# A change to a kernel

A Trainium2 kernel in raw Bass. Each change is traced through the code before it is run; then its result is given, and at the end why.

## The inputs

From the reference program:

~~~python
kernel_name = 'mk_xattn_ffn_d1_seqx_r8_581a45'
~~~

The reference program's inputs, by name, type and shape:

~~~text
x: float32 [16, 128, 256]
ctx_2048: float32 [16, 128, 256]
L0_xattn_theta_w: float32 [64, 128]
L0_xattn_theta_b: float32 [64]
L0_xattn_phi_w: float32 [64, 128]
L0_xattn_phi_b: float32 [64]
L0_xattn_g_w: float32 [64, 128]
L0_xattn_g_b: float32 [64]
L0_xattn_ln_gamma: float32 [64, 256]
L0_xattn_ln_beta: float32 [64, 256]
L0_xattn_out_w: float32 [128, 64]
L0_xattn_out_b: float32 [128]
L0_ffn_Wg: float32 [16, 256]
L0_ffn_W1: float32 [16, 176, 256]
L0_ffn_W3: float32 [16, 176, 256]
L0_ffn_W2: float32 [16, 256, 176]
L0_ffn_Ws1: float32 [352, 256]
L0_ffn_Ws3: float32 [352, 256]
L0_ffn_Ws2: float32 [256, 352]
~~~

## The kernel

This version passes the check below. Parts that the changes do not touch are left out, as marked.

~~~python
from contextlib import ExitStack
import numpy as np
import concourse.bass as bass
from concourse import mybir
ALU = mybir.AluOpType
ACT = mybir.ActivationFunctionType
AX = mybir.AxisListType
F32 = mybir.dt.float32
F16 = mybir.dt.float16
I32 = mybir.dt.int32
U32 = mybir.dt.uint32
P = 128
B = 16
T = 256
L = 64
NE = 16
# ... lines 17 to 21 left out
TOPK = 4
EPS = 1e-5
WS = 64.0
REGION = B * P + P
NT = (B * P * TOPK + NE * (P - 1)) // P + 1
NT += -NT % 8
SLOTS = NE * REGION
UP1 = 2 * NF
# ... lines 30 to 42 stand in the diff
NCOLS = _at
# ... lines 44 to 50 stand in the diff
        def sem(name):
            return stack.enter_context(nc.semaphore(name))
        def span(at, n):
            return slice(at, at + n) if isinstance(at, int) else bass.ds(at, n)
        def wait(eng, s, n):
            if not isinstance(n, int) or n > 0:
                eng.wait_ge(s, n)
# ... lines 58 to 62 left out
        def c(name, rows=P):
            a, b = COLS[name]
            return par[0:rows, a:b]
        small_at = COLS["thw"][0]
        def small(name, part, rows=P):
            a, b = COLS[name]
            return small16[0:rows, part, a - small_at:b - small_at]
# ... lines 70 to 73 left out
        xT_all = sb("xT_all", [P, B * 4 * P], F16)
# ... lines 75 to 100 left out
        hr16 = sb("hr16", [L + 1, 2, 2, T], F16)
# ... lines 102 to 106 left out
        Q = 4
# ... lines 108 to 117 left out
        grank = sb("grank", [P, Q * NG])
        gsel = sb("gsel", [P, Q * NG])
        gsub = sb("gsub", [P, Q * NG])
        masked = sb("masked", [P, Q * NE])
# ... lines 122 to 128 stand in the diff
        pad_rows = sb("pad_rows", [P, ROW32])
        slot = sb("slot", [P, Q * NE])
        onek = sb("onek", [P, Q * TOPK * NE])
        slot_f = sb("slot_f", [P, B * TOPK])
        slot_k = sb("slot_k", [P, B * TOPK], U32)
# ... lines 134 to 140 left out
        row_i = sb("row_i", [1, NT], I32)
        exp_e = sb("exp_e", [1, NT], I32)
        exp_i = sb("exp_i", [1, NT], I32)
        silu = sb("silu", [P, 2, NF])
        hid = sb("hid", [P, 2, NF])
        hh = sb("hh", [P, 2, 2 * NF], F16)
        hT = sb("hT", [FC, 2, 4 * P], F16)
        m = NT * NE
# ... lines 149 to 171 stand in the diff
        ctx_in_s = [sem("ctx_in0"), sem("ctx_in1")]
        par_in, wst_in0, wst_in1 = sem("par_in"), sem("wst_in0"), sem("wst_in1")
        x_in = [sem(f"x_in{i}") for i in range(4)]
        wst_in = [wst_in0, wst_in1]
        names = ("stat_done aggr_done r1_eps r1_done small_hi small_lo base_set xn_ready xhi_ready xlo_ready "
                 "chi_ready clo_ready hrlo_ready xc_ready th_mm ph_mm thph_ready g_mm g_ready s_mm max_ready "
                 "p_ready pt_mm pt_ready rs_ready t_mm tx_ready ts_done ta_done tmv_ready st_mm gmv_done vneg_ready "
                 "v_done trs_ready hc_done hpre_ready ht_mm hr_ready o_mm xr_ready st2_done mv2_ready v2_done "
# ... lines 180 to 188 stand in the diff
        FFN = "xt_mm xt_ready up_mm silu_ready h_ready hhi_ready hlo_ready ht_mm hT_ready dn_mm y_ready".split()
        SH = {n: sem(f"sh_{n}") for n in FFN}
        EX = {n: sem(f"ex_{n}") for n in FFN}
        LAG = {"xg_in": 0, "xt_ready": 1, "hlo_ready": 3, "hT_ready": 3}
        RS = {n: [sem(f"ex_{n}{m}") for m in range(RING)] for n in LAG}
        def ring_count(name, t, rel=None):
            if isinstance(t, int):
# ... lines 196 to 202 stand in the diff
        POOL_LAG = 13
        AFTER_COUNT = 6
        R1_WAITS = {0: 1, 4: 2, 7: 4}
        def pipeline(eng, step, shared_step, between=None):
            between = between or (lambda stage, n: None)
            for s in range(FIRST):
                step(s, s % 4)
                between("A", s)
            with eng.Fori(FIRST, B - 3, 4) as i:
                for v in range(4):
                    step(i + v, v)
            for s in range(B, STEPS):
                step(s, s % 4)
# ... lines 216 to 219 left out
            with eng.Fori(S_LOOP, B) as b:
# ... lines 221 to 224 left out
        def tile(s, v, lag, part, count=B):
            if not isinstance(s, int) or 0 <= s - lag < count:
                part(s - lag, (v - lag) % 4)
        def group(s, v, lag, part):
# ... lines 229 to 245 stand in the diff
            return not isinstance(n, int) or 0 <= n - lag < 2 * B
        U, H, Y = [TP, GP], [SP_, PT], [TS, HO]
        X16 = [b.bitcast(F16)[:, 0:4 * P] for b in (XB, LB)]
        H16 = [h.bitcast(F16)[0:FC, 0:4 * P] for h in H]
        block = stack.enter_context(nc.Block())
        @block.sync
        def _(sp):
# ... lines 253 to 256 left out
            sp.dma_start(x3[:, 0:4, :], xv[:, 0:4, :]).then_inc(x_in[0], 16)
            sp.dma_start(par[:, :], params).then_inc(par_in, 16)
            sp.dma_start(c3[:, 0:4, :], cv[:, 0:4, :]).then_inc(ctx_in_s[0], 16)
            sp.dma_start(hal[:, :], halves).then_inc(par_in, 16)
            for n in range(1, 4):
                sp.dma_start(x3[:, 4 * n:4 * n + 4, :], xv[:, 4 * n:4 * n + 4, :]).then_inc(x_in[n], 16)
                if n == 1:
                    sp.dma_start(c3[:, 4:B, :], cv[:, 4:B, :]).then_inc(ctx_in_s[1], 16)
            def load_weights(e, j):
                wait(sp, S["wl_ready"], e - 1)
                sp.dma_start(wst13[:, j, :], w13_in[span(e, 1), :, :].rearrange("a p f -> (a p) f")).then_inc(wst_in[j], 16)
                sp.dma_start(wst2[:, j, :], w2_in[span(e, 1), :, :].rearrange("a p f -> (a p) f")).then_inc(wst_in[j], 16)
            for e in range(2):
                load_weights(e, e)
            with sp.Fori(2, NU - 1, 2) as e:
# ... lines 272 to 280 stand in the diff
                n = sp.value_load(cnt_i[0:1, span(e, 1)], min_val=0, max_val=TOKENS)
                sp.dma_start(scatter_rows[bass.ds(e * REGION + n, P), :], pad_rows[:, :]).then_inc(S["tails_in"], 16)
            sp.wait_ge(S["tails_in"], 16 * (NE + 1))
            sp.wait_ge(S["scattered"], 16 * B * TOPK)
            sp.wait_ge(S["table_ready"], 1)
            def load_tile(t, v):
                if not isinstance(t, int) or t >= RING:
                    sp.wait_ge(RS["xt_ready"][v], ring_count("xt_ready", t - RING, v))
                r = sp.value_load(row_i[0:1, span(t, 1)], min_val=0, max_val=SLOTS)
                sp.dma_start(xg32[:, v, :], scatter_rows[bass.ds(r, P), :]).then_inc(RS["xg_in"][v], 16)
            for t in range(RING):
                load_tile(t, t)
# ... lines 293 to 305 stand in the diff
                             x_all[:, CB * n * T:CB * (n + 1) * T].rearrange("p (b t) -> p b t", t=T)).then_inc(S["out_written"], 16)
            sp.wait_ge(S["out_written"], 16 * B // CB)
        @block.scalar
        def _(act):
            A = nc.scalar.activation
            act.wait_ge(par_in, 32)
            def weights_high(s, u):
                j = u % 2
                act.wait_ge(wst_in[j], 16 * s + 32 - 16 * j)
                A(w[:, span(s * WU, 2 * UP1)], wst13[:, j, :], ACT.Copy, scale=WS)
                A(w[0:FC, span(s * WU + W13, 2 * T)], wst2[:, j, :], ACT.Copy, scale=WS).then_inc(S["wh_ready"], 1)
            def theta_phi(b, u):
# ... lines 318 to 320 left out
                wait(act, S["s_mm"], b - 1)
                A(th[:, j, :], TP[0:L, 0:T], ACT.Identity, bias=c("thb", L), scale=1 / WS)
                A(ph[:, j, :], TP[0:L, T:2 * T], ACT.Identity, bias=c("phb", L), scale=1 / WS).then_inc(S["thph_ready"], 1)
            def exps(b, u):
                j = u % 2
                act.wait_ge(S["max_ready"], b + 1)
                wait(act, S["pt_mm"], b - 1)
                wait(act, S["rs_ready"], b - 1)
# ... lines 329 to 332 left out
            def copy_pT(b, u):
                j = u % 2
                act.wait_ge(S["pt_mm"], b + 1)
                wait(act, S["t_mm"], b - 1)
                A(pT[:, j, :], PT, ACT.Copy).then_inc(S["pt_ready"], 1)
            def relu(b, u):
                j = u % 2
                act.wait_ge(S["ht_mm"], b + 1)
                wait(act, S["o_mm"], b - 1)
                A(hr16[0:L, j, 0, :], HO[0:L, 0:T], ACT.Relu).then_inc(S["hr_ready"], 1)
            def high(b, u):
                j = u % 2
                act.wait_ge(S["xn2_ready"], b + 1)
                A(rows_all[:, span(b * ROW, T)], xn2[:, j, :], ACT.Copy).then_inc(S["hi_ready"], 1)
            def normalised_high(b, u):
                act.wait_ge(S["xn_ready"], b + 1)
                wait(act, S["g_mm"], b - 1)
                wait(act, S["ph_mm"], b - 1)
                A(xn16[:, u % 2, 0, :], xn[:, u % 2, :], ACT.Copy).then_inc(S["xhi_ready"], 1)
            def context_high(b, u):
                if isinstance(b, int) and b in (0, 4):
                    act.wait_ge(ctx_in_s[b // 4], 16)
                wait(act, S["th_mm"], b - 1)
                A(ctx16[:, u % 2, 0, :], ctx_all[:, span(b * T, T)], ACT.Copy).then_inc(S["chi_ready"], 1)
            def copy_xT(b, u):
                act.wait_ge(S["xt_mm"], b + 1)
                A(xT_all[:, span(b * 4 * P, 4 * P)], XB16, ACT.Copy).then_inc(S["xt_ready"], 1)
            def route_exp(b0):
                act.wait_ge(S["route_z"], b0 + 4)
                A(qe[:, :], qz[:, :], ACT.Exp).then_inc(S["route_e"], 4)
            def step(s, v):
                tile(s, v, 2, exps)
                tile(s, v, 0, context_high)
                tile(s, v, 5, copy_xT)
                tile(s, v, 1, theta_phi)
                tile(s, v, 2, copy_pT)
                tile(s, v, 3, relu)
                tile(s, v, 4, high)
                tile(s, v, 0, normalised_high)
                tile(s, v, 2, weights_high, count=NU)
                group(s, v, 8, route_exp)
            def gate(G, n, j):
                act.wait_ge(G["up_mm"], n + 1)
                A(silu[:, j, :], U[j][:, 0:NF], ACT.Silu, scale=1 / WS).then_inc(G["silu_ready"], 1)
            def hidden_high(G, n, j):
                act.wait_ge(G["h_ready"], n + 1)
                wait(act, G["ht_mm"], n - 1)
                A(hh[:, j, 0:NF], hid[:, j, :], ACT.Copy).then_inc(G["hhi_ready"], 1)
            def sstep(b, u):
# ... lines 382 to 384 left out
                if shared(n, 1):
                    act.wait_ge(SH["ht_mm"], n)
                    wait(act, SH["dn_mm"], n - 2)
                    A(hT[:, 1 - u, :], H16[1 - u], ACT.Copy).then_inc(SH["hT_ready"], 1)
                if shared(n, 0):
                    hidden_high(SH, n, u)
            def between(stage, n):
# ... lines 392 to 399 stand in the diff
                if has(s, 1):
# ... lines 401 to 410 stand in the diff
            mm, tr = nc.tensor.matmul, nc.tensor.transpose
            ident = c("ident")
            pe.wait_ge(par_in, 32)
            pe.wait_ge(S["small_lo"], 1)
            def wparts(to, name, of, rows=P):
                for n, (wpart, part) in enumerate(((0, 0), (0, 1), (1, 0))):
                    i = mm(to, small(name, wpart, rows), of[:, part, :], start=n == 0, stop=n == 2)
                return i
            def theta(b, u):
                pe.wait_ge(S["clo_ready"], b + 1)
                wait(pe, S["thph_ready"], b)
                wparts(TP[0:L, 0:T], "thw", ctx16[:, u % 2, :, :]).then_inc(S["th_mm"], 1)
            def phi(b, u):
                pe.wait_ge(S["xlo_ready"], b + 1)
                wparts(TP[0:L, T:2 * T], "phw", xn16[:, u % 2, :, :]).then_inc(S["ph_mm"], 1)
            def project_g(b, u):
                pe.wait_ge(S["xlo_ready"], b + 1)
                wait(pe, S["g_ready"], b)
                for h in range(2):
                    for n, (wpart, part) in enumerate(((0, 0), (0, 1), (1, 0))):
                        i = mm(GP[:, h * L:(h + 1) * L], xn16[:, u % 2, part, h * P:(h + 1) * P], small("gw", wpart),
                               start=n == 0, stop=n == 2)
                i.then_inc(S["g_mm"], 1)
            def scores(b, u):
                j = u % 2
                pe.wait_ge(S["thph_ready"], b + 1)
                wait(pe, S["p_ready"], b)
# ... lines 438 to 440 left out
            def transpose_p(b, u):
                j = u % 2
                pe.wait_ge(S["p_ready"], b + 1)
                wait(pe, S["pt_ready"], b)
# ... lines 445 to 448 left out
            def attend(b, u):
# ... lines 450 to 452 left out
                wait(pe, S["gmv_done"], b)
# ... lines 454 to 458 left out
            def mean_all(b, u):
                j = u % 2
                pe.wait_ge(S["tmv_ready"], b + 1)
                mm(TS[:, 2 * L:2 * L + 2], c("mean"), tmv[:, j, :], start=True, stop=True).then_inc(S["st_mm"], 1)
            def transpose_h(b, u):
                j = u % 2
                pe.wait_ge(S["hpre_ready"], b + 1)
                wait(pe, S["xr_ready"], b)
# ... lines 467 to 500 left out
            def step(s, v):
                tile(s, v, 2, scores)
                tile(s, v, 4, project_out)
                tile(s, v, 3, mean_all)
                tile(s, v, 1, theta)
                tile(s, v, 5, transpose_rows)
                tile(s, v, 1, phi)
                group(s, v, 11, count)
                tile(s, v, 2, transpose_p)
                tile(s, v, 1, project_g)
                tile(s, v, 5, router)
                tile(s, v, 3, transpose_h)
                tile(s, v, 2, attend)
# ... lines 514 to 530 left out
            def sstep(b, u):
# ... lines 532 to 540 left out
                if shared(n, 1):
                    pe.wait_ge(SH["hlo_ready"], n)
                    wait(pe, SH["hT_ready"], n - 2)
                    transpose_hidden(SH["ht_mm"], 1 - u)
                if shared(n, 2):
                    if u == 0:
                        wait(pe, SH["y_ready"], b - 1)
# ... lines 548 to 553 left out
            pe.wait_ge(S["table_ready"], 1)
            pe.wait_ge(S["wl_ready"], NU)
            pe.wait_ge(SH["y_ready"], B)
# ... lines 557 to 559 left out
            def estep(s, step_v, r):
                v = step_v % RING
                k = (v + 1) % 2
                def ready(name, lag):
                    t = s - lag
                    pe.wait_ge(RS[name][(v - lag) % RING], ring_count(name, t) if r is None else r)
                if has(s, 3):
                    ready("hlo_ready", 3)
                    transpose_hidden(EX["ht_mm"], k)
                if has(s, 0):
                    ready("xg_in", 0)
                    for q in range(4):
                        i = tr(X16[v % 2][:, q * P:(q + 1) * P], xg[:, v, q * P:(q + 1) * P], ident16)
                    i.then_inc(EX["xt_mm"], 1)
                if has(s, 1):
                    e = pe.value_load(exp_i[0:1, span(s - 1, 1)], min_val=2 * WU, max_val=(NU - 1) * WU)
                    up_weights[step_v] = e
                    ready("xt_ready", 1)
                    up(EX["up_mm"], k, lambda q: xT[:, k, q * P:(q + 1) * P], e)
                if has(s, 3):
                    if r is not None and step_v >= 2:
                        e = up_weights[step_v - 2]
                    else:
                        e = pe.value_load(exp_i[0:1, span(s - 3, 1)], min_val=2 * WU, max_val=(NU - 1) * WU)
                    ready("hT_ready", 3)
                    if r is None and s >= NT:
                        pe.wait_ge(EX["y_ready"], s - 4)
                    down(EX["dn_mm"], k, Y[k], e, start=True, stop=True)
            expert_pipeline(pe, estep)
        @block.vector
        def _(dve):
            V = nc.vector
            rows3d = rows32[:, :].rearrange("p (b c) -> p b c", c=ROW32)
            rows3 = lambda a, n: a[:, :].rearrange("p (q e) -> p q e", e=n)
# ... lines 594 to 600 left out
            V.memset(pad_rows[:, :], 0.0).then_inc(S["meta_set"], 1)
            V.memset(hr16[L:L + 1, :, 0, :], 1.0)
            V.memset(hr16[L:L + 1, :, 1, :], 0.0)
            stats1(0)
            dve.wait_ge(par_in, 32)
# ... lines 606 to 614 stand in the diff
            dve.wait_ge(S["small_hi"], 1)
            V.scalar_tensor_tensor(small16[:, 1, :], small32, WS, small16[:, 0, :], ALU.mult, ALU.subtract).then_inc(S["small_lo"], 1)
            def normalise(b, u):
                j = u % 2
                if isinstance(b, int) and b in R1_WAITS:
                    dve.wait_ge(S["r1_done"], R1_WAITS[b])
                wait(dve, S["xlo_ready"], b - 1)
                V.tensor_scalar(xn[:, j, :], x_all[:, span(b * T, T)], mv1[:, span(b, 1), 0:1].rearrange("p a c -> p (a c)"),
                                r1[:, span(b, 1)], ALU.subtract, ALU.mult).then_inc(S["xn_ready"], 1)
            def relu_low(b, u):
                dve.wait_ge(S["hr_ready"], b + 1)
                V.scalar_tensor_tensor(hr16[0:L, u % 2, 1, :], HO[0:L, 0:T], 0.0, hr16[0:L, u % 2, 0, :], ALU.max, ALU.subtract).then_inc(S["hrlo_ready"], 1)
            def values(b, u):
                j = u % 2
                dve.wait_ge(S["g_mm"], b + 1)
                wait(dve, S["t_mm"], b - 1)
                V.scalar_tensor_tensor(g_sb[:, j, :], GP[:, 0:2 * L], 1 / WS, c("gb"), ALU.mult, ALU.add).then_inc(S["g_ready"], 1)
            def row_max(b, u):
                j = u % 2
                dve.wait_ge(S["s_mm"], b + 1)
                wait(dve, S["p_ready"], b - 1)
# ... lines 636 to 640 left out
            def attended(b, u):
# ... lines 642 to 644 left out
                V.tensor_tensor(tx[:, j, :].rearrange("p (h l) -> p h l", h=2), TS[:, 0:2 * L].rearrange("p (h l) -> p h l", h=2),
                                rsum[:, j, :].unsqueeze(2).broadcast_to([P, 2, L]), ALU.mult).then_inc(S["tx_ready"], 1)
# ... lines 647 to 654 left out
            def latent_moments(b, u):
                j = u % 2
                dve.wait_ge(S["ta_done"], b + 1)
                V.scalar_tensor_tensor(tmv[:, j, 1:2], tmv[:, j, 0:1], tmv[:, j, 0:1], tmv[:, j, 1:2], ALU.mult, ALU.add).then_inc(S["tmv_ready"], 1)
            def latent_all(b, u):
                dve.wait_ge(S["st_mm"], b + 1)
                V.tensor_copy(gmv[:, u % 2, :], TS[:, 2 * L:2 * L + 2]).then_inc(S["gmv_done"], 1)
            def latent_var(b, u):
                j = u % 2
                dve.wait_ge(S["gmv_done"], b + 1)
                wait(dve, S["trs_ready"], b - 1)
                V.scalar_tensor_tensor(vneg[:, j:j + 1], gmv[:, j, 0:1], gmv[:, j, 0:1], gmv[:, j, 1:2],
                                       ALU.mult, ALU.subtract).then_inc(S["vneg_ready"], 1)
            def latent_centre(b, u):
                j = u % 2
                V.scalar_tensor_tensor(tx[:, j, :], tx[:, j, :], gmv[:, j, 0:1], c("gamma"), ALU.subtract, ALU.mult).then_inc(S["hc_done"], 1)
            def latent_out(b, u):
# ... lines 672 to 674 left out
                wait(dve, S["ht_mm"], b - 1)
                V.scalar_tensor_tensor(hpre[:, j, :], tx[:, j, :], trs[:, j:j + 1], c("beta"), ALU.mult, ALU.add).then_inc(S["hpre_ready"], 1)
            def residual(b, u):
                dve.wait_ge(S["o_mm"], b + 1)
                dve.wait_ge(S["xc_ready"], b + 1)
                xs = x_all[:, span(b * T, T)]
# ... lines 681 to 706 left out
            def bc(a, n):
                return a.unsqueeze(2).broadcast_to([P, a.shape[1], n])
            def by_k(a):
                return rows3(a, NE).unsqueeze(2).broadcast_to([P, Q, TOPK, NE])
            def route_max(b0):
                dve.wait_ge(S["lg_ready"], b0 + 4)
                V.tensor_reduce(qm[:, :], rows3(lg, NE), AX.X, ALU.max).then_inc(S["route_max"], 4)
            def route_less_max(b0):
                dve.wait_ge(S["route_max"], b0 + 4)
                V.tensor_tensor(rows3(qz, NE), rows3(lg, NE), bc(qm[:, :], NE), ALU.subtract).then_inc(S["route_z"], 4)
            def route_sum(b0):
                dve.wait_ge(S["route_e"], b0 + 4)
                V.tensor_reduce(qs[:, :], rows3(qe, NE), AX.X, ALU.add).then_inc(S["route_sum"], 4)
# ... lines 720 to 722 left out
            def route_score(b0):
                dve.wait_ge(S["route_recip"], b0 + 4)
                V.tensor_tensor(rows3(score, NE), rows3(qe, NE), bc(qr[:, :], NE), ALU.mult).then_inc(S["route_score"], 4)
            def group_max(b0):
                dve.wait_ge(S["route_score"], b0 + 4)
                V.tensor_reduce(gmax[:, :], rows3(score, NG), AX.X, ALU.max).then_inc(S["group_max"], 4)
# ... lines 729 to 735 left out
            def group_equal(b0):
                e3q = geq[:, :].rearrange("p (q g) -> p q g", q=Q)
                dve.wait_ge(S["group_cmp"], b0 + 4)
                V.tensor_tensor(e3q, e3q, c("lower").unsqueeze(1).broadcast_to([P, Q, NG * NG]), ALU.mult).then_inc(S["group_eq"], 4)
            def group_before(b0):
                dve.wait_ge(S["group_eq"], b0 + 4)
                V.tensor_tensor(gcmp[:, :], gcmp[:, :], geq[:, :], ALU.add).then_inc(S["group_before"], 4)
            def group_rank(b0):
                dve.wait_ge(S["group_before"], b0 + 4)
                V.tensor_reduce(grank[:, :], gcmp[:, :].rearrange("p (g h) -> p g h", h=NG), AX.X, ALU.add).then_inc(S["group_rank"], 4)
            def group_choose(b0):
                dve.wait_ge(S["group_rank"], b0 + 4)
                V.tensor_scalar(gsel[:, :], grank[:, :], float(TOPG), None, ALU.is_lt)
                V.tensor_scalar(gsub[:, :], grank[:, :], float(TOPG), -1.0, ALU.is_lt, ALU.add).then_inc(S["group_chosen"], 4)
            def mask_mult(b0):
                dve.wait_ge(S["group_chosen"], b0 + 4)
                V.tensor_tensor(rows3(masked, NG), rows3(score, NG), bc(gsel[:, :], NG), ALU.mult).then_inc(S["mask_mult"], 4)
            def mask_add(b0):
                dve.wait_ge(S["mask_mult"], b0 + 4)
                V.tensor_tensor(rows3(masked, NG), rows3(masked, NG), bc(gsub[:, :], NG), ALU.add).then_inc(S["masked"], 4)
            def top_values(b0):
                dve.wait_ge(S["masked"], b0 + 4)
                own_wait(dve)
                for q in range(Q):
                    i = V.max(top8[:, 8 * q:8 * q + 8], masked[:, q * NE:(q + 1) * NE])
                i.then_inc(S["top_values"], 4)
            def top_four(b0):
                dve.wait_ge(S["top_values"], b0 + 4)
                V.memset(rows3(top8, 8)[:, :, TOPK:8], -1.0).then_inc(S["top_four"], 4)
            def top_replace(b0):
                dve.wait_ge(S["top_four"], b0 + 4)
                own_wait(dve)
                for q in range(Q):
                    i = V.match_replace(repl[:, q * NE:(q + 1) * NE], top8[:, 8 * q:8 * q + 8], masked[:, q * NE:(q + 1) * NE], -2.0)
# ... lines 770 to 780 stand in the diff
            def rank_mask(b0):
                dve.wait_ge(S["rank_scan"], b0 + 4)
                V.tensor_tensor(cum[:, :], cum[:, :], sel[:, :], ALU.mult).then_inc(S["rank"], 4)
            def rank_one_hot(b0):
                dve.wait_ge(S["rank"], b0 + 4)
                V.tensor_tensor(onek[:, :].rearrange("p (q k e) -> p q k e", q=Q, k=TOPK), by_k(cum),
                                c("rank").rearrange("p (k e) -> p k e", k=TOPK).unsqueeze(1).broadcast_to([P, Q, TOPK, NE]),
                                ALU.is_equal).then_inc(S["one_hot"], 4)
# ... lines 789 to 794 stand in the diff
                                base[:, :].unsqueeze(1).broadcast_to([P, Q, NE]), ALU.add).then_inc(S["slots"], 4)
                dve.wait_ge(S["slots"], b0 + 4)
                V.tensor_tensor(base[:, :], base[:, :], LB[:, 128:128 + NE], ALU.add).then_inc(S["pre_read"], 4)
            def slots_by_rank(b0):
                dve.wait_ge(S["slots"], b0 + 4)
                dve.wait_ge(S["one_hot"], b0 + 4)
                V.tensor_tensor(onek[:, :].rearrange("p (q k e) -> p q k e", q=Q, k=TOPK),
                                onek[:, :].rearrange("p (q k e) -> p q k e", q=Q, k=TOPK), by_k(slot), ALU.mult).then_inc(S["slots_by_rank"], 4)
            def slots_sum(b0):
                dve.wait_ge(S["slots_by_rank"], b0 + 4)
                V.tensor_reduce(slot_f[:, span(b0 * TOPK, Q * TOPK)], onek[:, :].rearrange("p (q e) -> p q e", e=NE),
                                AX.X, ALU.add).then_inc(S["slots_sum"], 4)
            def slots_out(b0):
                dve.wait_ge(S["slots_sum"], b0 + 4)
                V.tensor_copy(slot_k[:, span(b0 * TOPK, Q * TOPK)], slot_f[:, span(b0 * TOPK, Q * TOPK)]).then_inc(S["slot_ready"], 4)
            def step(s, v):
                tile(s, v, 3, attended)
                tile(s, v, 3, latent_stats)
                tile(s, v, 3, latent_aggr)
                tile(s, v, 3, latent_moments)
                group(s, v, 10, mask_mult)
                group(s, v, 11, chosen_diff)
                group(s, v, 9, route_sum)
                tile(s, v, 2, row_max)
                group(s, v, 11, chosen)
                group(s, v, 9, route_recip)
                group(s, v, 11, rank_scan)
                tile(s, v, 4, residual)
                group(s, v, 10, mask_add)
                group(s, v, 11, rank_mask)
                group(s, v, 9, route_score)
                tile(s, v, 3, latent_all)
                tile(s, v, 2, values)
                tile(s, v, 3, latent_var)
                tile(s, v, 4, stats2)
                group(s, v, 9, group_max)
                tile(s, v, 3, latent_centre)
                tile(s, v, 4, aggr2)
                group(s, v, 11, rank_one_hot)
                group(s, v, 11, slots)
                group(s, v, 9, group_compare)
                tile(s, v, 0, normalise)
                group(s, v, 10, top_values)
                tile(s, v, 3, latent_out)
                group(s, v, 9, group_equal)
                tile(s, v, 3, weights_low, count=NU)
                tile(s, v, 4, normalise2)
                group(s, v, 11, slots_by_rank)
                group(s, v, 10, top_four)
                tile(s, v, 5, logits)
# ... lines 845 to 850 stand in the diff
                group(s, v, 11, slots_out)
                group(s, v, 8, route_max)
                group(s, v, 9, group_choose)
                group(s, v, 8, route_less_max)
                group(s, v, 10, top_replace)
            def hidden(G, n, j):
                dve.wait_ge(G["silu_ready"], n + 1)
                V.scalar_tensor_tensor(hid[:, j, :], U[j][:, NF:UP1], 1 / WS, silu[:, j, :], ALU.mult, ALU.mult).then_inc(G["h_ready"], 1)
            def hidden_low(G, n, j, done, by):
                dve.wait_ge(G["hhi_ready"], n + 1)
                V.tensor_tensor(hh[:, j, NF:2 * NF], hid[:, j, :], hh[:, j, 0:NF], ALU.subtract).then_inc(done, by)
            tv = [0]
            def link(i):
                tv[0] += 1
                i.then_inc(S["table_v"], 1)
                dve.wait_ge(S["table_v"], tv[0])
            i3 = ind.rearrange("p (t e) -> p t e", e=NE)
            c3 = indc.rearrange("p (t e) -> p t e", e=NE)
            ends = ntc[0:1, :].unsqueeze(1).broadcast_to([1, NT, NE])
            def count_tokens():
                dve.wait_ge(S["pre_read"], B)
                link(V.tensor_tensor(cnt[:, :], base[:, :], c("base"), ALU.subtract))
# ... lines 873 to 881 left out
                link(V.tensor_tensor(i3, ends, c("tau", 1).unsqueeze(2).broadcast_to([1, NT, NE]), ALU.is_le))
# ... lines 883 to 888 left out
                link(V.tensor_tensor(trow[:, :], c("tau", 1), tst0[:, :], ALU.subtract))
# ... lines 890 to 897 left out
            def tile_weights():
                V.tensor_copy(exp_e[:, :], te[:, :])
                V.tensor_scalar(exp_i[:, :], te[:, :], float(WU), float(2 * WU), ALU.mult, ALU.add).then_inc(S["table_ready"], 1)
            b0 = B - Q
            def between(stage, n):
# ... lines 903 to 929 left out
                elif n == 8:
                    chosen_diff(b0)
                    chosen(b0)
                elif n == 9:
                    rank_scan(b0)
# ... lines 935 to 940 stand in the diff
                elif n == 12:
                    slots_by_rank(b0)
                elif n == 13:
                    slots_sum(b0)
# ... lines 945 to 963 left out
            def sstep(b, u):
# ... lines 965 to 969 left out
                if shared(n, 0):
                    hidden_low(SH, n, u, SH["hlo_ready"], 1)
                if u == 1 and shared(n, 2):
                    dve.wait_ge(SH["dn_mm"], n - 1)
# ... lines 974 to 981 stand in the diff
                    wait(dve, EX["dn_mm"], s - 4)
                    V.tensor_copy(hT[:, k, :], H16[k]).then_inc(RS["hT_ready"][(v - 3) % RING], 16)
# ... lines 984 to 990 stand in the diff
                if has(s, 1):
# ... lines 992 to 1002 stand in the diff
            pool.wait_ge(par_in, 32)
            def rstd1(n):
                rs = r1[:, 4 * n:4 * n + 4]
                pool.wait_ge(S["aggr_done"], 4 * n + 4)
                G.tensor_scalar(rs, mv1[:, 4 * n:4 * n + 4, 1:2].rearrange("p b c -> p (b c)"), EPS, None, ALU.add).then_inc(S["r1_eps"], 1)
                pool.wait_ge(S["r1_eps"], n + 1)
                G.tensor_tensor(rs, rs, c("half")[:, 0:4], ALU.pow).then_inc(S["r1_done"], 1)
            rstd1(0)
            half = c("half")[:, 0:1]
            def add_context(b, u):
# ... lines 1013 to 1015 left out
                xs = x_all[:, b * T:(b + 1) * T]
                G.tensor_tensor(xs, xs, ctx_all[:, b * T:(b + 1) * T], ALU.add).then_inc(S["xc_ready"], 1)
            def context_low(b, u):
                pool.wait_ge(S["chi_ready"], b + 1)
                G.tensor_tensor(ctx16[:, u % 2, 1, :], ctx_all[:, b * T:(b + 1) * T], ctx16[:, u % 2, 0, :], ALU.subtract).then_inc(S["clo_ready"], 1)
            def latent_rstd(b, u):
                j = u % 2
                pool.wait_ge(S["vneg_ready"], b + 1)
                wait(pool, S["hpre_ready"], b - 1)
                G.tensor_scalar(vpos[:, j:j + 1], vneg[:, j:j + 1], -1.0, EPS, ALU.mult, ALU.add).then_inc(S["v_done"], 1)
                pool.wait_ge(S["v_done"], b + 1)
                G.tensor_tensor(trs[:, j:j + 1], vpos[:, j:j + 1], half, ALU.pow).then_inc(S["trs_ready"], 1)
            def rstd2(b, u):
                j = u % 2
                pool.wait_ge(S["mv2_ready"], b + 1)
                wait(pool, S["xn2_ready"], b - 1)
                G.tensor_scalar(v2[:, j:j + 1], mv2[:, j, 1:2], EPS, None, ALU.add).then_inc(S["v2_done"], 1)
                pool.wait_ge(S["v2_done"], b + 1)
                G.tensor_tensor(r2[:, j:j + 1], v2[:, j:j + 1], half, ALU.pow).then_inc(S["r2_ready"], 1)
            def normalised_low(b, u):
                pool.wait_ge(S["xhi_ready"], b + 1)
                G.tensor_tensor(xn16[:, u % 2, 1, :], xn[:, u % 2, :], xn16[:, u % 2, 0, :], ALU.subtract).then_inc(S["xlo_ready"], 1)
            def low(b, u):
                pool.wait_ge(S["hi_ready"], b + 1)
                G.tensor_tensor(rows_all[:, b * ROW + T:b * ROW + 2 * T], xn2[:, u % 2, :], rows_all[:, b * ROW:b * ROW + T],
                                ALU.subtract).then_inc(S["lo_ready"], 1)
            def scatter_to(k):
                def part(b, u):
# ... lines 1044 to 1049 stand in the diff
            scatter = [scatter_to(k) for k in range(TOPK)]
            def step(s, v):
                tile(s, v, 5, low)
                tile(s, v, 1, context_low)
                tile(s, v, 1, normalised_low)
                tile(s, v, 13, scatter[0])
                tile(s, v, 12, scatter[3])
                tile(s, v, 3, latent_rstd)
                tile(s, v, 2, add_context)
                tile(s, v, 4, rstd2)
                tile(s, v, 12, scatter[1])
                tile(s, v, 13, scatter[2])
            for s in range(B + POOL_LAG):
# ... lines 1063 to 1082 stand in the diff
    g = np.arange(NG)
    return {
        "ident": np.eye(P, dtype=np.float32),
        "mean": np.full((P, P), 1.0 / P, np.float32),
        "lower": tile(g[None, :] < g[:, None]),
# ... lines 1088 to 1095 stand in the diff
def kernel(x, ctx_2048, L0_xattn_theta_w, L0_xattn_theta_b, L0_xattn_phi_w, L0_xattn_phi_b, L0_xattn_g_w,
           L0_xattn_g_b, L0_xattn_ln_gamma, L0_xattn_ln_beta, L0_xattn_out_w, L0_xattn_out_b, L0_ffn_Wg,
           L0_ffn_W1, L0_ffn_W3, L0_ffn_W2, L0_ffn_Ws1, L0_ffn_Ws3, L0_ffn_Ws2):
    import concourse.bacc as bacc
    from concourse.bass_utils import run_bass_kernel_spmd
    f = lambda a: np.asarray(a)
    consts, halves = constants()
    def rows(a):
        full = np.zeros((P, a.shape[1]), np.float32)
        full[:a.shape[0]] = a
        return full
    latent = lambda a: f(a).T.reshape(2, P, L).transpose(1, 0, 2).reshape(P, 2 * L)
    consts.update({
        "gamma": latent(L0_xattn_ln_gamma), "beta": latent(L0_xattn_ln_beta),
        "gb": np.broadcast_to(np.tile(f(L0_xattn_g_b), 2), (P, 2 * L)),
        "thw": f(L0_xattn_theta_w).T, "phw": f(L0_xattn_phi_w).T, "gw": f(L0_xattn_g_w).T,
        "wg": f(L0_ffn_Wg).T.reshape(2, P, NE).transpose(1, 0, 2).reshape(P, 2 * NE),
        "outw": rows(np.concatenate([f(L0_xattn_out_w).T, f(L0_xattn_out_b).reshape(1, P)])),
        "thb": rows(f(L0_xattn_theta_b).reshape(L, 1)), "phb": rows(f(L0_xattn_phi_b).reshape(L, 1)),
# ... lines 1115 to 1131 left out
~~~

## The check

Each version is built for the chip and then run in the instruction-level simulator with its race detector on. The run must end, and the outputs must be finite and agree with the reference within bounds. A version can fail by a data race, a semaphore race, a deadlock, NaN or inf, wrong values, a read of memory that it has not written, or a refusal by the build. The simulator fills memory that was never written with NaN and refuses most reads of bytes that still belong to an earlier tile.

## Change 1, to the kernel above

~~~diff
--- before.py
+++ after.py
@@ -30,13 +30,13 @@
 W13 = 2 * 2 * UP1
 W2 = 2 * 2 * T
 WU = W13 + W2
-ROW32 = T + NE + 1
+ROW32 = T + 2 * NE
 ROW = 2 * ROW32
 TOKENS = B * P
 COLS = {}
 _at = 0
 for _n, _w in (("ident", P), ("mean", P), ("lower", NG * NG), ("rank", TOPK * NE), ("carry", 4 * NE),
-               ("base", NE), ("token", B), ("pad", 1), ("tau", NT), ("half", NE), ("gamma", 2 * L), ("beta", 2 * L), ("gb", 2 * L),
+               ("base", NE), ("first", B), ("pad", 1), ("tau", NT), ("half", NE), ("gamma", 2 * L), ("beta", 2 * L), ("gb", 2 * L),
                ("thw", L), ("phw", L), ("gw", L), ("wg", 2 * NE), ("outw", P), ("thb", 1), ("phb", 1)):
     COLS[_n] = (_at, _at + _w)
     _at += _w
@@ -44,7 +44,7 @@
 SMALL = COLS["outw"][1] - COLS["thw"][0]
 def build(nc, x, ctx_in, params, halves, w13_in, w2_in, out):
     scatter_rows = nc.dram_tensor("slot_rows", (SLOTS + P, ROW32), F32, kind="Internal").ap()
-    sums = [nc.dram_tensor(f"sums{j}", (TOKENS + P, T), F32, kind="Internal").ap() for j in range(2)]
+    ranked = nc.dram_tensor("ranked", (TOPK * TOKENS + P, T), F32, kind="Internal").ap()
     with ExitStack() as stack:
         def sb(name, shape, dt=F32):
             return stack.enter_context(nc.sbuf_tensor(name, shape, dt))
@@ -122,7 +122,6 @@
         top8 = sb("top8", [P, Q * 8])
         repl = sb("repl", [P, Q * NE])
         sel = sb("sel", [P, Q * NE])
-        diff = sb("diff", [P, Q * NE])
         sel16 = sb("sel16", [P, Q * NE], F16)
         cum = sb("cum", [P, Q * NE])
         base = sb("base", [P, NE])
@@ -149,23 +148,25 @@
         ind, indc = ctx_all[0:1, 0:m], ctx_all[0:1, m:2 * m]
         te, tst0, trow, tval = (ctx_all[0:1, 2 * m + n * NT:2 * m + (n + 1) * NT] for n in range(4))
         RING = 4
-        META = NE + 1
+        YR = 4
+        MR = 8
+        META = 2 * NE
         _at = [0]
         def reuse(n):
             _at[0] += n
             assert _at[0] <= B * T
             return ctx_all[:, _at[0] - n:_at[0]]
-        meta = reuse(NT * META)
+        meta = reuse(MR * META)
         xg32 = reuse(RING * ROW32)
         xg = xg32.bitcast(F16).rearrange("p (j c) -> p j c", j=RING)
         xg32 = xg32.rearrange("p (j c) -> p j c", j=RING)
         xT = reuse(2 * 2 * P).bitcast(F16).rearrange("p (j c) -> p j c", j=2)
-        y_sb = reuse(2 * T).rearrange("p (j c) -> p j c", j=2)
+        y_sb = reuse(YR * T).rearrange("p (j c) -> p j c", j=YR)
         CB = 4
-        def part(n, j):
-            at = ((n % 2) * 2 + j) * 2 * CB * T
-            return (xT_all if n < 2 else w)[:, at:at + 2 * CB * T].bitcast(F32)
-        idx = sb("idx", [P, 2], U32)
+        def part(n, k):
+            at = (n * TOPK + k) * 2 * CB * T
+            return w[:, at:at + 2 * CB * T].bitcast(F32)
+        idx = sb("idx", [P, YR], U32)
         bank = [stack.enter_context(nc.psum_tensor(f"bank{i}", [P, 512], F32)) for i in range(8)]
         TP, GP, SP_, PT, TS, HO, XB, LB = [b[:, :] for b in bank]
         XB16 = XB.bitcast(F16)[:, 0:4 * P]
@@ -180,9 +181,9 @@
                  "r2_ready xn2_ready hi_ready lo_ready xt_mm xt_ready l_mm lg_ready wh_ready wl_ready "
                  "route_max route_z route_e route_sum route_recip route_score group_max group_cmp group_eq group_before "
                  "group_rank group_chosen mask_mult masked top_values top_four top_replaced chosen_diff chosen rank_scan "
-                 "rank one_hot weights_set slots slots_by_rank slots_sum sel_ready pre_mm pre_read "
+                 "rank one_hot weights_set slots slots_by_rank slots_sum dest_set sel_ready pre_mm pre_read "
                  "slot_ready scattered zero_set counts_ready "
-                 "table_v table_ready tails_in out_written acc_v sums_zero meta_set idx_set").split()
+                 "table_v table_ready tails_in out_written acc_v meta_set").split()
         S = {n: sem(n) for n in names}
         part_in = [sem(f"part_in{n}") for n in range(B // CB)]
         acc_done = sem("acc_done")
@@ -196,7 +197,7 @@
                 return 16 * (t // RING + 1) + (16 if t % RING >= RING - LAG[name] else 0)
             m = rel % RING
             return 4 * (t - m) + 16 + (16 if m >= RING - LAG[name] else 0)
-        y_out = [sem("y_out0"), sem("y_out1")]
+        y_out = [sem(f"y_out{m}") for m in range(YR)]
         FIRST = 8
         STEPS = B + 5
         S_LOOP = 12
@@ -229,17 +230,17 @@
             if (v - lag) % 4 == 0 and (not isinstance(s, int) or 0 <= s - lag < B - 4):
                 part(s - lag)
         BODY = 6 * RING
-        assert (NT - 2 * RING) % BODY == 0
+        assert (NT - 2 * RING) % BODY == 0 and BODY % MR == 0 and NT % MR == 0 and 2 * RING == MR
         def expert_pipeline(eng, step, lags=3):
             for s in range(2 * RING):
-                step(s, s % RING, None)
+                step(s, s, None)
             with eng.Fori(2 * RING, NT - BODY + 1, BODY) as i:
                 for v in range(BODY):
                     if v % RING == 0:
                         r = eng.snap(4 * (i + v) + 16)
                     step(i + v, v, r)
             for s in range(NT, NT + lags):
-                step(s, s % RING, None)
+                step(s, s % MR + MR, None)
         def has(s, lag):
             return not isinstance(s, int) or 0 <= s - lag < NT
         def shared(n, lag):
@@ -272,9 +273,6 @@
                 load_weights(e, 0)
                 load_weights(e + 1, 1)
             sp.wait_ge(S["zero_set"], 1)
-            for j in range(2):
-                sp.dma_start(sums[j].rearrange("(b p) t -> p b t", p=P),
-                             pad_rows[:, 0:T].unsqueeze(1).broadcast_to([P, B + 1, T])).then_inc(S["sums_zero"], 16)
             sp.dma_start(scatter_rows[SLOTS:SLOTS + P, :], pad_rows[:, :]).then_inc(S["tails_in"], 16)
             sp.wait_ge(S["counts_ready"], 1)
             with sp.Fori(0, NE) as e:
@@ -293,13 +291,13 @@
             with sp.Fori(RING, NT - RING + 1, RING) as t:
                 for v in range(RING):
                     load_tile(t + v, v)
-            for j in range(2):
-                sp.wait_ge(y_out[j], 8 * NT)
-            sv = [a[0:TOKENS, :].rearrange("(b p) t -> p b t", p=P) for a in sums]
+            for m in range(YR):
+                sp.wait_ge(y_out[m], 16 * NT // YR)
+            rv = ranked[0:TOPK * TOKENS, :].rearrange("(k b p) t -> k p b t", k=TOPK, p=P)
             ov = out.rearrange("b p t -> p b t")
             for n in range(B // CB):
-                for j in range(2):
-                    sp.dma_start(part(n, j).rearrange("p (b t) -> p b t", t=T), sv[j][:, CB * n:CB * n + CB, :]).then_inc(part_in[n], 16)
+                for k in range(TOPK):
+                    sp.dma_start(part(n, k).rearrange("p (b t) -> p b t", t=T), rv[k][:, CB * n:CB * n + CB, :]).then_inc(part_in[n], 16)
             for n in range(B // CB):
                 sp.wait_ge(acc_done, n + 1)
                 sp.dma_start(ov[:, CB * n:CB * n + CB, :],
@@ -392,8 +390,8 @@
                 if stage == "S" and n == 0:
                     route_exp(B - Q)
             pipeline(act, step, sstep, between)
-            def estep(s, v, r):
-                v %= RING
+            def estep(s, step_v, r):
+                v = step_v % RING
                 k = (v + 1) % 2
                 if has(s, 1):
                     gate(EX, s - 1, k)
@@ -401,10 +399,12 @@
                     hidden_high(EX, s - 1, k)
                 if has(s, 3):
                     t = s - 3
+                    m, at = (step_v - 3) % YR, (step_v - 3) % MR * META
                     e = act.value_load(exp_e[0:1, span(t, 1)], min_val=0, max_val=NE - 1)
+                    wait(act, y_out[m], 4 * (t - m))
+                    A(idx[:, m:m + 1], meta[:, span(e + (at + NE), 1)], ACT.Copy)
                     act.wait_ge(EX["dn_mm"], t + 1)
-                    wait(act, y_out[k], 8 * (t - k))
-                    A(y_sb[:, k, :], Y[k][:, 0:T], ACT.Copy, scale=meta[:, span(t * META + e, 1)]).then_inc(EX["y_ready"], 1)
+                    A(y_sb[:, m, :], Y[k][:, 0:T], ACT.Copy, scale=meta[:, span(e + at, 1)]).then_inc(EX["y_ready"], 1)
             expert_pipeline(act, estep)
         @block.tensor
         def _(pe):
@@ -606,9 +606,8 @@
             for name, lag in LAG.items():
                 for m in range(RING - lag, RING):
                     dve.sem_inc(RS[name][m], 16)
-            V.tensor_copy(rows3d[:, :, ROW32 - 1:ROW32], c("token").unsqueeze(2))
             dve.wait_ge(S["meta_set"], 1)
-            V.tensor_copy(pad_rows[:, ROW32 - 1:ROW32], c("pad")).then_inc(S["zero_set"], 1)
+            V.tensor_copy(pad_rows[:, T + NE:ROW32], c("pad").broadcast_to([P, NE])).then_inc(S["zero_set"], 1)
             small32 = par[:, small_at:small_at + SMALL]
             V.tensor_scalar(small16[:, 0, :], small32, WS, None, ALU.mult).then_inc(S["small_hi"], 1)
             V.tensor_copy(base[:, :], c("base")).then_inc(S["base_set"], 1)
@@ -770,11 +769,11 @@
                 i.then_inc(S["top_replaced"], 4)
             def chosen_diff(b0):
                 dve.wait_ge(S["top_replaced"], b0 + 4)
-                V.tensor_tensor(diff[:, :], masked[:, :], repl[:, :], ALU.subtract).then_inc(S["chosen_diff"], 4)
+                V.tensor_tensor(repl[:, :], masked[:, :], repl[:, :], ALU.subtract).then_inc(S["chosen_diff"], 4)
             def chosen(b0):
                 dve.wait_ge(S["chosen_diff"], b0 + 4)
-                V.tensor_scalar(sel16[:, :], diff[:, :], 2.0, None, ALU.is_ge).then_inc(S["sel_ready"], 4)
-                V.tensor_scalar(sel[:, :], diff[:, :], 2.0, None, ALU.is_ge).then_inc(S["chosen"], 4)
+                V.tensor_scalar(sel16[:, :], repl[:, :], 2.0, None, ALU.is_ge).then_inc(S["sel_ready"], 4)
+                V.tensor_scalar(sel[:, :], repl[:, :], 2.0, None, ALU.is_ge).then_inc(S["chosen"], 4)
             def rank_scan(b0):
                 dve.wait_ge(S["chosen"], b0 + 4)
                 V.tensor_tensor_scan(cum[:, :], c("carry"), sel[:, :], 0.0, ALU.mult, ALU.add).then_inc(S["rank_scan"], 4)
@@ -789,6 +788,10 @@
             def token_weights(b0):
                 dve.wait_ge(S["chosen"], b0 + 4)
                 V.tensor_tensor(rows3d[:, span(b0, Q), T:T + NE], rows3(score, NE), rows3(sel, NE), ALU.mult).then_inc(S["weights_set"], 4)
+            def destinations(b0):
+                dve.wait_ge(S["rank"], b0 + 4)
+                V.scalar_tensor_tensor(rows3d[:, span(b0, Q), T + NE:T + 2 * NE], rows3(cum, NE), float(TOKENS),
+                                       bc(c("first")[:, span(b0, Q)], NE), ALU.mult, ALU.add).then_inc(S["dest_set"], 4)
             def slots(b0):
                 dve.wait_ge(S["pre_mm"], b0 + 4)
                 V.tensor_tensor(rows3(slot, NE), LB[:, 64:64 + Q * NE].rearrange("p (q e) -> p q e", e=NE),
@@ -845,6 +848,7 @@
                 tile(s, v, 2, recip)
                 group(s, v, 9, group_before)
                 group(s, v, 11, token_weights)
+                group(s, v, 11, destinations)
                 group(s, v, 11, slots_sum)
                 group(s, v, 9, group_rank)
                 tile(s, v, 3, relu_low)
@@ -935,6 +939,7 @@
                     rank_mask(b0)
                 elif n == 10:
                     token_weights(b0)
+                    destinations(b0)
                     slots(b0)
                 elif n == 11:
                     rank_one_hot(b0)
@@ -974,8 +979,8 @@
                     xs = x_all[:, span((b - 1) * T, T)]
                     V.scalar_tensor_tensor(xs, Y[0][:, 0:T], 1 / WS, xs, ALU.mult, ALU.add).then_inc(SH["y_ready"], 1)
             pipeline(dve, step, sstep, lambda stage, n: stage == "A" and between(stage, n))
-            def estep(s, v, r):
-                v %= RING
+            def estep(s, step_v, r):
+                v = step_v % RING
                 k = (v + 1) % 2
                 if has(s, 3):
                     dve.wait_ge(EX["ht_mm"], s - 2)
@@ -984,7 +989,9 @@
                 if has(s, 0):
                     dve.wait_ge(EX["xt_mm"], s + 1)
                     wait(dve, EX["up_mm"], s - 1)
-                    V.tensor_copy(meta[:, span(s * META, META)], xg32[:, v, T:ROW32])
+                    wait(dve, EX["y_ready"], s - MR + 1)
+                    at = step_v % MR * META
+                    V.tensor_copy(meta[:, at:at + META], xg32[:, v, T:ROW32])
                     V.tensor_copy(xT[:, v % 2, :], X16[v % 2]).then_inc(RS["xt_ready"][v], 16)
                 if has(s, 2):
                     hidden_low(EX, s - 2, v % 2, RS["hlo_ready"][(v - 2) % RING], 16)
@@ -992,11 +999,12 @@
                     hidden(EX, s - 1, k)
             expert_pipeline(dve, estep)
             for n in range(B // CB):
-                dve.wait_ge(part_in[n], 32)
+                dve.wait_ge(part_in[n], 16 * TOPK)
                 xs = x_all[:, CB * n * T:CB * (n + 1) * T]
-                V.scalar_tensor_tensor(xs, part(n, 0), 1 / WS, xs, ALU.mult, ALU.add).then_inc(S["acc_v"], 1)
-                dve.wait_ge(S["acc_v"], n + 1)
-                V.scalar_tensor_tensor(xs, part(n, 1), 1 / WS, xs, ALU.mult, ALU.add).then_inc(acc_done, 1)
+                for k in range(TOPK):
+                    if k:
+                        dve.wait_ge(S["acc_v"], n * (TOPK - 1) + k)
+                    V.scalar_tensor_tensor(xs, part(n, k), 1 / WS, xs, ALU.mult, ALU.add).then_inc(*((S["acc_v"], 1) if k < TOPK - 1 else (acc_done, 1)))
         @block.gpsimd
         def _(pool):
             G = nc.gpsimd
@@ -1044,6 +1052,7 @@
                     if u == 0:
                         pool.wait_ge(S["slot_ready"], b + 4)
                         pool.wait_ge(S["weights_set"], b + 4)
+                        pool.wait_ge(S["dest_set"], b + 4)
                     G.indirect_dma_start(scatter_rows, bass.IndirectOffsetOnAxis(ap=slot_k[:, b * TOPK + k:b * TOPK + k + 1], axis=0),
                                          rows32[:, b * ROW32:(b + 1) * ROW32], None).then_inc(S["scattered"], 16)
                 return part
@@ -1063,20 +1072,16 @@
                 step(s, s % 4)
                 if 1 <= s <= 3:
                     rstd1(s)
-            pool.wait_ge(S["sums_zero"], 32)
-            def add_tile(t, j):
+            def place_tile(t, m):
                 pool.wait_ge(EX["y_ready"], t + 1)
-                wait(pool, y_out[j], 8 * (t - j))
-                G.tensor_copy(idx[:, j:j + 1], meta[:, span(t * META + NE, 1)]).then_inc(S["idx_set"], 1)
-                pool.wait_ge(S["idx_set"], t + 1)
                 own_wait(pool)
-                G.indirect_dma_start(sums[j], bass.IndirectOffsetOnAxis(ap=idx[:, j:j + 1], axis=0),
-                                     y_sb[:, j, :], None, compute_op=ALU.add).then_inc(y_out[j], 16)
-            for t in range(2):
-                add_tile(t, t)
-            with pool.Fori(2, NT - 1, 2) as t:
-                add_tile(t, 0)
-                add_tile(t + 1, 1)
+                G.indirect_dma_start(ranked, bass.IndirectOffsetOnAxis(ap=idx[:, m:m + 1], axis=0),
+                                     y_sb[:, m, :], None).then_inc(y_out[m], 16)
+            for t in range(YR):
+                place_tile(t, t)
+            with pool.Fori(YR, NT - YR + 1, YR) as t:
+                for m in range(YR):
+                    place_tile(t + m, m)
 def constants():
     k = np.arange(P)
     tile = lambda a: np.broadcast_to(np.asarray(a, np.float32).reshape(1, -1), (P, np.asarray(a).size))
@@ -1088,8 +1093,8 @@
         "rank": tile(np.repeat(np.arange(1, TOPK + 1), NE)),
         "carry": tile(np.tile(np.arange(NE) > 0, 4)),
         "base": tile(np.arange(NE) * REGION),
-        "token": (k[:, None] + P * np.arange(B)[None, :]).astype(np.float32),
-        "pad": (TOKENS + k[:, None]).astype(np.float32),
+        "first": (k[:, None] + P * np.arange(B)[None, :] - TOKENS).astype(np.float32),
+        "pad": (TOPK * TOKENS + k[:, None]).astype(np.float32),
         "tau": tile(np.arange(NT)),
         "half": np.full((P, NE), -0.5, np.float32),
     }, np.concatenate([np.eye(P), k[:, None] < k[None, :], np.ones((P, P))], 1).astype(np.float16)
~~~

### Trace

1. Hunks in order.
- ROW32 goes from 273 to 288. COLS "token" becomes "first", same width.
- DRAM `sums` pair becomes `ranked`, (4*2048+128, 256).
- `diff` is dropped.
- META becomes 32, meta gets 8 slots, y_sb and idx get 4. `part` lies only in `w`.
- Semaphores: `dest_set` added, `sums_zero` and `idx_set` removed, y_out now 4.
- `expert_pipeline` passes a longer step_v.
- SP: no zeroing; waits four y_out, loads 16 parts.
- ACT: writes idx, then y_sb.
- DVE: pad columns, in-place repl, `destinations`, meta ring, four-way accumulate.
- Pool: waits dest_set, `place_tile` scatters plainly.
- Constants "first" and "pad" change.

2. Sizes. 16*128*4 = 8192, plus 16*127 = 2032, gives 10224; //128 = 79, +1 = 80, so NT = 80. The asserts hold: (80-8)%24 = 0, 24%8 = 0, 80%8 = 0, 2*4 = 8. The reuse of ctx_all is meta 0..256, xg32 256..1408, xT 1408..1920, y_sb 1920..2944, below 4096. SBUF growth is 960 bytes if rows_all is sized by ROW (its line is left out), plus 60 for pad_rows, plus 8 for idx, minus 256 for diff: small.

3. Do the moved overlays hit live table data on partition 0 (ind, indc, te and others up to 2*1280+320 = 2880)? xg32 now covers most of ind and part of indc; SP loads it only after `sp.wait_ge(S["table_ready"], 1)`, incremented by the last DVE table instruction shown. meta is written by DVE itself, after its wait on `xt_mm`, which PE increments only after its own `table_ready` wait. y_sb covers te; ACT writes it after dn_mm, and PE passed `pe.wait_ge(S["table_ready"], 1)`. The overlay is closed by table_ready.

4. Destinations. After rank_mask, cum is the rank 1..4 where chosen and 0 elsewhere. `cum*TOKENS + first` with first = token - 2048 gives (rank-1)*2048 + token: rank 1, token 0 gives 0; rank 4, token 2047 gives 8191. Unchosen experts get a negative value, but a row in expert e's region was sent there because e was chosen, and ACT reads column `e + at + NE`. All 8192 rows of ranked are thus written once, so the final reads meet no unwritten row.

5. Synchronisation of `destinations`. It waits `S["rank"]` b0+4, incremented by rank_mask. Inside the loop it runs at lag 11 after rank_mask; for the last group it runs at between n == 10, after n == 9. Groups 0, 4, 8, 12 bring dest_set to 16. Pool waits dest_set b+4 at u == 0, and later b of the group follow on the same queue. Operands are [P,4,16] each, in1 a zero-step broadcast, immediate 2048.0: legal shapes, all in SBUF from partition 0.

6. In-place repl: `repl = masked - repl`, then chosen waits chosen_diff and reads repl twice. The next group's top_replace comes several steps later on the same DVE queue, after rank_scan's wait on `chosen`, which covers both reads. No row column stays unwritten.

7. Pad rows. The memset increments meta_set, DVE waits it, then copies pad (8192+p) into 16 columns and increments zero_set, which SP awaits. The removed sums_zero wait on Pool goes with its DMAs on SP, so nothing waits on a missing count.

8. Meta ring. Slot is step_v % 8. Prologue s = 0..7 passes s. Loop s = 8+24k+v, and s%8 = v%8. Epilogue s = 80 passes 8. ACT at s = 80 has t = 77: (8-3)%8 = 5 = 77%8, and (8-3)%4 = 1 = 77%4. At loop v = 0, s = 8: t = 5, -3%8 = 5, -3%4 = 1. Indices agree; highest column is 224+16+15 = 255.

9. Does DVE overwrite meta too early? At s = 8 it waits y_ready >= 1, tile 0 finished; at s = 79, >= 72, tile 71. y_ready is on the ACT instruction that makes the second of the two meta reads. Does ACT read meta before it is written, since the idx copy now precedes the dn_mm wait? At s = t+3 gate has waited up_mm >= t+3, and PE's up(t+2) waited xt_ready(t+2), which follows that meta copy on DVE. At s = 82, t = 79, the earlier up_mm 80 already covers it.

10. y ring. ACT waits y_out[m] >= 4*(t-m): t = 5, m = 1 gives 16; t = 79, m = 3 gives 304, nineteen DMAs. One DMA is in flight per semaphore, since the next requires y_ready of its tile, after that wait. This is the arrangement the Trainium skill (DMA page) asks for: one semaphore per in-flight slot. Pool trips are t = 0..3, then 4..76 by 4, ending at 79. The final SP wait is 16*80/4 = 320 each. idx is written by the ACT instruction before y_sb on a FIFO engine, and Pool awaits y_ready t+1.

11. Circular wait? DVE step s needs tile s-8's y, done at ACT step s-5, which needs PE down(s-8) at PE step s-5 and Pool's DMA of tile s-12. All lie earlier, so no cycle.

12. PE uses `up_weights[step_v]`; its definition is left out. Prologue and epilogue have r None, so they reload e; the epilogue writes only index 8. Loop v >= 2 reads index v-2 set in the same body.

13. part in w: (n*4+k)*2048 reaches 32768 fp16 columns. NF is left out, as is w's declaration; with two chunks of FC rows NF is likely above 128, giving WU above 2048 and 18 units above 36864, if w holds 18 units. SP's loads follow all y_out, so PE has finished with w. part_in gets 4*16 = 64 = 16*TOPK. acc_v waits are n*3+k: n = 0 gives 1,2,3; n = 3 gives 10,11,12, matching three increments per n.

14. Do two scatters in flight hit the same ranked rows? Real destinations are unique. Pad rows 8192+p are shared between tiles: the row at SLOTS is all padding and trailing tiles probably point there, so neighbouring tiles may write the same rows from different y_out slots with no wait between. The bytes are never read: rv covers rows 0..8191. Values are unharmed, but a detector resolving indirect rows could report a write-write overlap. The Trainium skill gives no order between DMAs of one queue. The unchanged kernel has unordered indirect scatters into scatter_rows, with unique rows, so it does not settle how they are compared. This stays a possible fault.

15. Weighing. Arithmetic, counts and rings agree. The riskiest new access is the ACT read of meta for idx before dn_mm, closed by `gate(EX, s - 1, k)`'s up_mm wait; the remaining doubts are the overlapping pad-row writes (a race if seen) and w's unseen size. The forecast is a pass.

Verdict before the run: it passes the check (chance of passing: 72 in 100).

### Result

The version failed with a data race.

~~~text
RaceCondition: Single-core race (core 0)
WRITE(ranked) without proper synchronization with prior op WRITE(ranked) that updates y_out3 to 288, but this WRITE only waited on y_out3 >= 272. Both are SDMA packets (numbered per (queue, engine) ring, over the whole run, in the order their producers registered them): prior is packet #135 on SWDGE queue 0 (qPoolDynamic) engine 13; current is packet #136 on SWDGE queue 0 (qPoolDynamic) engine 0: different SDMA engines of one queue, and nothing but a waited semaphore orders packets across engines. Remedy: wait the earlier DMA's semaphore before issuing the later one, or keep every packet of on [cut]
Prior Instruction I-8946 :  PL DMACopy out=[dt.float32@ranked_set:[[256, 8320], [1, 256]]] in=[dt.float32@ctx_all_set+2688:[[4096, 128], [1, 256]], dt.uint32@idx_set+3:[[4, 128], [1, 1]], R[Pool_last_index_8944]] queue=qPoolDynamic mode=Copy oob_is_err=True cce_op=AluOpType.bypass single_packet=False ant_dge_precooked=False  update:S[y_out3]+=16
Current Instruction I-8925 :  PL DMACopy out=[dt.float32@ranked_set:[[256, 8320], [1, 256]]] in=[dt.float32@ctx_all_set+1920:[[4096, 128], [1, 256]], dt.uint32@idx_set:[[4, 128], [1, 1]], R[Pool_last_index_8923]] queue=qPoolDynamic mode=Copy oob_is_err=True cce_op=AluOpType.bypass single_packet=False ant_dge_precooked=False  update:S[y_out0]+=16
~~~

## Trying a fix

Step 14 found it: `y_out3` at 288 is tile 71's scatter, and I-8925, slot 0, is tile 72's; 272 covers only tile 67. Shared pad rows of `ranked` meet. Each `y_out` slot needs its own pad rows, which keeps four scatters in flight; the message is cut.

~~~diff
--- before.py
+++ after.py
@@ -34,8 +34,9 @@
 ROW = 2 * ROW32
 TOKENS = B * P
+YR = 4
 COLS = {}
 _at = 0
 for _n, _w in (("ident", P), ("mean", P), ("lower", NG * NG), ("rank", TOPK * NE), ("carry", 4 * NE),
-               ("base", NE), ("first", B), ("pad", 1), ("tau", NT), ("half", NE), ("gamma", 2 * L), ("beta", 2 * L), ("gb", 2 * L),
+               ("base", NE), ("first", B), ("pad", YR), ("tau", NT), ("half", NE), ("gamma", 2 * L), ("beta", 2 * L), ("gb", 2 * L),
                ("thw", L), ("phw", L), ("gw", L), ("wg", 2 * NE), ("outw", P), ("thb", 1), ("phb", 1)):
     COLS[_n] = (_at, _at + _w)
@@ -45,5 +46,5 @@
 def build(nc, x, ctx_in, params, halves, w13_in, w2_in, out):
     scatter_rows = nc.dram_tensor("slot_rows", (SLOTS + P, ROW32), F32, kind="Internal").ap()
-    ranked = nc.dram_tensor("ranked", (TOPK * TOKENS + P, T), F32, kind="Internal").ap()
+    ranked = nc.dram_tensor("ranked", (TOPK * TOKENS + YR * P, T), F32, kind="Internal").ap()
     with ExitStack() as stack:
         def sb(name, shape, dt=F32):
@@ -149,5 +150,4 @@
         te, tst0, trow, tval = (ctx_all[0:1, 2 * m + n * NT:2 * m + (n + 1) * NT] for n in range(4))
         RING = 4
-        YR = 4
         MR = 8
         META = 2 * NE
@@ -608,5 +608,5 @@
                     dve.sem_inc(RS[name][m], 16)
             dve.wait_ge(S["meta_set"], 1)
-            V.tensor_copy(pad_rows[:, T + NE:ROW32], c("pad").broadcast_to([P, NE])).then_inc(S["zero_set"], 1)
+            V.memset(pad_rows[:, T + NE:ROW32], float(TOPK * TOKENS + YR * P)).then_inc(S["zero_set"], 1)
             small32 = par[:, small_at:small_at + SMALL]
             V.tensor_scalar(small16[:, 0, :], small32, WS, None, ALU.mult).then_inc(S["small_hi"], 1)
@@ -992,5 +992,7 @@
                     wait(dve, EX["y_ready"], s - MR + 1)
                     at = step_v % MR * META
-                    V.tensor_copy(meta[:, at:at + META], xg32[:, v, T:ROW32])
+                    V.tensor_copy(meta[:, at:at + NE], xg32[:, v, T:T + NE])
+                    V.tensor_scalar(meta[:, at + NE:at + META], xg32[:, v, T + NE:ROW32],
+                                    c("pad")[:, step_v % YR:step_v % YR + 1], None, ALU.min)
                     V.tensor_copy(xT[:, v % 2, :], X16[v % 2]).then_inc(RS["xt_ready"][v], 16)
                 if has(s, 2):
@@ -1095,5 +1097,5 @@
         "base": tile(np.arange(NE) * REGION),
         "first": (k[:, None] + P * np.arange(B)[None, :] - TOKENS).astype(np.float32),
-        "pad": (TOPK * TOKENS + k[:, None]).astype(np.float32),
+        "pad": (TOPK * TOKENS + k[:, None] + P * np.arange(YR)[None, :]).astype(np.float32),
         "tau": tile(np.arange(NT)),
         "half": np.full((P, NE), -0.5, np.float32),
~~~

Pad rows carry 8704; `ALU.min` turns that into 8192 + 128 * slot + partition and leaves real destinations, at most 8191, alone. Slots no longer share rows, and tile t-4, which does, is waited on through ACT and `y_ready`. The new DVE write precedes the `xt_ready` increment. Risks: the left-out packing of `params` with three more columns, whether `par` stays intact that late, and the unseen size of `w`. A pass is likely. Chance of passing: 84 in 100.

The patched version passed the check.

The pass confirms that giving every `y_out` slot its own pad rows clears the race; the patched version was not run on a chip. It cures the fault: the conflicting writes are gone and four scatters may still be in flight, at the price of 384 more rows in `ranked` and one more DVE instruction per tile. "Each `y_out` slot needs its own pad rows" is too strong: waiting for the earlier slots' `y_out` would also order the writes.

## Why change 1 failed

The rule is in the Trainium skill's DMA page: placing two DMAs on one queue does not order their writes, and a waited completion semaphore does. Before the change, `sums[j]` and `wait(pool, y_out[j], 8 * (t - j))` kept one scatter in flight per tensor, so repeated pad rows were safe.

On a chip (not run) the code shows no harm: `rv` leaves the pad rows unread. Only the checker objects.

The trace in hindsight. Step 14 kept its finding only as a possible fault, since the bytes are never read and it did not know how the detector compares indirect rows. The check names any race as a failure, whether or not the bytes are read. Step 15 then called the ACT read of `meta`, which was properly ordered, the riskiest new access and forecast a pass.

Step 10 proved order per slot only and did not ask about two slots sharing one tensor. One `sums[j]` for each `y_out[j]` showed what had been protecting the pad rows. The wait per slot survives on ACT as `wait(act, y_out[m], 4 * (t - m))`; the merging of the tensors is what took the protection away. With 128 pad destinations for all padding and NT = 80 against at most 79 needed tiles, overlap near the end was likely, though the rows of trailing tiles are left out.

Step 13's doubt about the size of `w` was a guess about left-out lines; the patched version keeps the same layout and passes.

To carry over. When scatters kept apart by one tensor and one wait per slot are merged into one tensor with several in flight, check the padding destinations as well as the real ones: dump rows repeated between scatters that no wait orders are a write-write race for the checker even if nothing reads them.
